# A change to a kernel

A Trainium2 kernel in raw Bass. Each change is traced through the code before it is run; then its result is given, and at the end why.

## The inputs

From the reference program:

~~~python
kernel_name = 'mk_gnn_resnorm_d4_gnn_r32_3f2481'
~~~

The reference program's inputs, by name, type and shape:

~~~text
x: float32 [3125, 16]
src: int32 [100000]
dst: int32 [100000]
edge_attr_3: float32 [100000, 3]
edge_attr_48: float32 [100000, 48]
edge_attr_8: float32 [100000, 8]
edge_type_8: int32 [100000]
edge_weight: float32 [100000]
L0_gnn_W1: float32 [32, 16]
L0_gnn_b1: float32 [32]
L0_gnn_W2: float32 [16, 32]
L0_gnn_b2: float32 [16]
L1_gnn_W1: float32 [8, 16, 16]
L1_gnn_root1: float32 [16, 16]
L1_gnn_b1: float32 [16]
L1_gnn_W2: float32 [8, 16, 16]
L1_gnn_root2: float32 [16, 16]
L1_gnn_b2: float32 [16]
L2_gnn_fc0_w1: float32 [48, 48]
L2_gnn_fc0_b1: float32 [48]
L2_gnn_fc0_w2: float32 [48, 320]
L2_gnn_fc0_b2: float32 [320]
L2_gnn_fc1_w1: float32 [48, 48]
L2_gnn_fc1_b1: float32 [48]
L2_gnn_fc1_w2: float32 [48, 320]
L2_gnn_fc1_b2: float32 [320]
L2_gnn_bn0_gs: float32 [16]
L2_gnn_bn0_bs: float32 [16]
L2_gnn_bn0_gv: float32 [4]
L2_gnn_bn1_gs: float32 [16]
L2_gnn_bn1_bs: float32 [16]
L3_gnn_root_w: float32 [16, 16]
L3_gnn_root_b: float32 [16]
L3_gnn_edge_w: float32 [8, 256]
L3_gnn_edge_b: float32 [256]
~~~

## The kernel

This version passes the check below. Parts that the changes do not touch are left out, as marked.

~~~python
from contextlib import ExitStack
import numpy as np
import concourse.bass as bass
from concourse import mybir
NODES, EDGES = 3125, 100000
P = 125
HI = NODES // P
TILES = EDGES // P
G = 8
GROUPS = TILES // G
HALF = G // 2 * P
STEPS = GROUPS // 2
F = 16
HID = 32
REL = 8
D48 = 48
ND8 = 8
NV = 4
MSG2 = F + 3 * NV
W2 = 320
REL_COLS = REL * F + F
EDGE_COLS = (ND8 + 1) * F + F
T3 = (ND8 + 1) * F
KB = 4
KGROUPS = [(q * KB, min(KB, HI - q * KB)) for q in range((HI + KB - 1) // KB)]
LO_D, HI_D, LO_S, HI_S, WEIGHT, NORM, RX, RY, RZ, HITYPE = range(10)
NM = 10
SRC_COLS = 4 * HI
IX_SRC, IX_DST, IX_SRCREL = range(3)
PASSES = [
# ... lines 31 to 39 left out
FUNCS = ["rnorm", "dis", "ln0", "ln1_exp", "ln1_log", "ln1", "bn0", "bnv", "bn1", "ln2", "ln3"]
MIXES = ["rel1", "rel2", "edge"]
LN_EPS = 1e-5
def gnn_kernel(nc, x, src, dst, vec3, ea48t, ea8, etype, eweight, w1t, b1, w2t, b2, relw1, relb1, relw2, relb2,
               fc0w1, fc0b1, fc0w2, fc1w1, fc1b1, fc1w2, bn0gs, bn0bs, bn0gv, bn1gs, bn1bs, edgew, edgeb, out):
    f32, i32 = mybir.dt.float32, mybir.dt.int32
    ALU, ACT, X = mybir.AluOpType, mybir.ActivationFunctionType, mybir.AxisListType.X
    ctx = ExitStack()
    with ctx:
        def sb(name, shape, dt=f32):
            return ctx.enter_context(nc.sbuf_tensor(name, shape, dt))
        def sem(name):
            return ctx.enter_context(nc.semaphore(name))
        tab = {"gcn1": (NODES, F), "gcn2": (NODES, F), "rel1": (NODES * REL, F),
               "rel2": (NODES * REL, F), "ten1": (NODES, F), "ten2": (NODES, MSG2), "edge": (NODES, T3)}
        tab = {k: nc.dram_tensor(f"table_{k}", s, f32, kind="Internal").ap() for k, s in tab.items()}
        meta = sb("meta", [P, TILES, NM])
        index = sb("index", [P, 3, TILES], i32)
        ring_meta = sb("ring_meta", [P, 2, G, NM])
# ... lines 59 to 61 left out
        gathered = sb("gathered", [P, 2, G, T3])
        onehot = sb("onehot", [P, 2, G, P])
        distance = sb("distance", [P, 2, G, P])
        spread = sb("spread", [P, 2, G, HI * MSG2])
        hidden = sb("hidden", [2 * D48 + 1, 2, HALF])
        onehot_t = sb("onehot_t", [P, 2, HALF])
        ring_norm = sb("ring_norm", [P, 2, G])
        hot_hi = sb("hot_hi", [P, 2, G, HI])
        message = sb("message", [P, 2, G, MSG2])
        prod = sb("prod", [P, 2, G, W2])
        operand = sb("operand", [P, 2, G, F + NV])
        vprod = sb("vprod", [P, 2, G, 3 * NV])
        tsum = sb("tsum", [P, 2, G, F + NV])
# ... lines 75 to 92 left out
        bfc1 = [sb(f"bfc1_{n}", [2 * D48, 1]) for n in range(2)]
# ... lines 94 to 110 left out
        ps_acc = ctx.enter_context(nc.psum_tensor("ps_acc", [128, 2, 512], f32))
        ps_w = ctx.enter_context(nc.psum_tensor("ps_w", [128, 2, 2, 512], f32))
        ps_h = ctx.enter_context(nc.psum_tensor("ps_h", [128, 2, 512], f32))
# ... lines 114 to 153 left out
                if kind in ("tensor1", "tensor2"):
# ... lines 155 to 161 left out
        N_LOADS = 3 + 2 + 1 + 2 + 1 + len(brow) + 2 * 2 * 3 + KB * 5
        TABLE_ORDER = ["gcn1", "gcn2", "rel1", "rel2", "ten1", "ten2", "edge"]
        block = ctx.enter_context(nc.Block())
        @block.sync
        def _(sp):
            def load(to, of):
                sp.dma_start(to, of).then_inc(loaded, 16)
            load(src_i, src)
            load(dst_i, dst)
# ... lines 171 to 192 left out
            def store(name, of):
                sp.wait_ge(table_ready, TABLE_ORDER.index(name) + 1)
                sp.dma_start(tab[name].rearrange("(p h) c -> p h c", p=P), of).then_inc(stored[name], 16)
            for name, kind, ix, gcols, mcols, side in PASSES:
# ... lines 197 to 213 left out
                with sp.Fori(0, STEPS) as i:
                    for s in range(2):
                        sp.wait_ge(q.inputs_used, 2 * i + s + 1)
                        sp.wait_ge(q.onehot_ready, 2 * i + s + 1)
                        at = i * (2 * G) + s * G
# ... lines 219 to 221 left out
                        if kind in ("tensor1", "tensor2"):
                            sp.wait_ge(q.hidden_done, 2 * i + s + 1)
                            sp.dma_start(ring_ea48[:, s, :], ea48t[:, bass.ds(i * (2 * HALF) + s * HALF, HALF)]).then_inc(q.ea48_in[s], 16)
                        if kind == "edge":
                            sp.dma_start(ring_ea8[:, s, :, :], ea8[:, bass.ds(at, G), :]).then_inc(q.meta_in[s], 16)
                        sp.dma_start(ring_meta[:, s, :, :], meta[:, bass.ds(at, G), :]).then_inc(q.meta_in[s], 16)
                sp.wait_ge(q.inputs_used, GROUPS + 2)
                sp.wait_ge(q.onehot_ready, GROUPS + 2)
                if ix is not None:
# ... lines 231 to 235 left out
        def _(pool):
            nc.gpsimd.iota(iota_i[:, 0:256], [[1, 256]], base=0, channel_multiplier=0)
            nc.gpsimd.iota(iota_i[:, 256:257], [[1, 1]], base=0, channel_multiplier=1).then_inc(iota_made, 1)
            for name, kind, ix, gcols, mcols, side in PASSES:
# ... lines 240 to 244 left out
                with pool.Fori(0, STEPS) as i:
                    for s in range(2):
                        pool.wait_ge(q.index_in[s], 16 * (i + 1))
                        pool.sem_inc(gathers_begun, 1)
                        for j in range(G):
                            pool.indirect_dma_start(
                                gathered[:, s, j, 0:gcols], None, tab[name],
                                bass.IndirectOffsetOnAxis(ap=ring_index[:, s, j:j + 1], axis=0),
                                engine_sem=q.index_used if j == G - 1 else None,
                            ).then_inc(q.gather_in[s], 16)
        @block.scalar
        def _(act):
            def func(name, to, of, fn, **kw):
                n = FUNCS.index(name)
                act.wait_ge(func_asked, n + 1)
                nc.scalar.activation(to, of, fn, **kw).then_inc(func_done, 1)
            def mix(name, width):
                base = len(KGROUPS) * (1 + MIXES.index(name))
                for n, (h0, hn) in enumerate(KGROUPS):
                    act.wait_ge(mix_t, base + n + 1)
                    nc.scalar.copy(xt[0:hn * F, n % 2, :], ps_h[0:hn * F, n % 2, 0:P]).then_inc(mix_ts, 1)
                    act.wait_ge(mix_o, base + n + 1)
                    halves = 2 if hn == KB else 1
                    per = hn // halves
                    for u in range(halves):
                        last = nc.scalar.copy(mixed[:, h0 + u * per:h0 + (u + 1) * per, 0:width],
                                              ps_w[0:P, n % 2, u, 0:per * width].rearrange("p (h c) -> p h c", c=width))
                    last.then_inc(mix_os, 1)
            def onehot_part(q, i, s, side):
                act.wait_ge(q.meta_in[s], q.meta_dmas * 16 * (i + 1))
                act.wait_ge(q.spread_used, 2 * i + s + 1)
                lo = LO_S if side == "s" else LO_D
                for j in range(G):
                    last = nc.scalar.activation(distance[:, s, j, :], iota[:, 0:P], ACT.Abs,
                                                bias=ring_meta[:, s, j, lo:lo + 1], scale=-1.0)
                last.then_inc(distance_made, 1)
            n_groups = [0]
            def onehots(q, i, s, side):
                onehot_part(q, i, s, side)
                act.wait_ge(distance_made, 2 * i + s + 1 + n_groups[0])
                nc.scalar.activation(onehot[:, s, :, :], distance[:, s, :, :], ACT.Relu,
                                     bias=ones[:, 0:1], scale=-1.0).then_inc(q.onehot_ready, 1)
            func("rnorm", f_b, f_a, ACT.Sqrt)
            def onehot_pass(name, side):
                q = sems[name]
                act.sem_inc(q.onehot_ready, 2)
                with act.Fori(0, STEPS) as i:
                    for s in range(2):
                        onehots(q, i, s, side)
                n_groups[0] += GROUPS
            onehot_pass("count", "d")
            func("dis", cols[:, 2, :], cols[:, 1, :], ACT.Sqrt)
            q = sems["gcn1"]
            act.sem_inc(q.onehot_ready, 2)
            act.sem_inc(q.turned_in, 2)
            with act.Fori(0, STEPS) as i:
                for s in range(2):
                    onehots(q, i, s, "d")
                    for k in range(2):
                        act.wait_ge(q.turned, 4 * i + 2 * s + k + 1)
                        nc.scalar.copy(onehot_t[:, k, :], ps_h[0:P, k, 0:HALF]).then_inc(q.turned_in, 1)
            n_groups[0] += GROUPS
            for n, (h0, hn) in enumerate(KGROUPS):
                act.wait_ge(mix_t, n + 1)
                nc.scalar.copy(xt[0:hn * F, n % 2, :], ps_h[0:hn * F, n % 2, 0:P]).then_inc(mix_ts, 1)
                act.wait_ge(gcn_h, n + 1)
                nc.scalar.activation(ht[0:hn * HID, n % 2, :], ps_w[0:hn * HID, n % 2, 0, 0:P], ACT.Relu,
                                     bias=b1col[0:hn * HID, 0:1]).then_inc(gcn_hs, 1)
                act.wait_ge(mix_o, n + 1)
                nc.scalar.copy(t1[:, h0:h0 + hn, 0:F],
                               ps_w[0:P, n % 2, 1, 0:hn * F].rearrange("p (h c) -> p h c", c=F)).then_inc(mix_os, 1)
            onehot_pass("gcn2", "d")
            func("ln0", cols[:, 2, :], cols[:, 1, :], ACT.Sqrt)
# ... lines 318 to 320 left out
            onehot_pass("rel2", "d")
            func("ln1_exp", t1[:, :, 0:F], acc[:, :, 0:F], ACT.Exp)
            func("ln1_log", cols[:, 2, :], cols[:, 1, :], ACT.Ln)
            func("ln1", cols[:, 2, :], cols[:, 1, :], ACT.Sqrt)
            for n, name in enumerate(("ten1", "ten2")):
                q = sems[name]
                act.sem_inc(q.onehot_ready, 2)
                with act.Fori(0, STEPS) as i:
                    for s in range(2):
                        act.wait_ge(q.hidden_done, 2 * i + s + 1 + 2)
                        nc.scalar.activation(hidden[0:2 * D48, s, :], ps_h[0:2 * D48, s, 0:HALF],
                                             ACT.Relu, bias=bfc1[n][:, 0:1]).then_inc(q.hidden_ready, 1)
                        onehots(q, i, s, "s")
                n_groups[0] += GROUPS
                if n == 0:
                    func("bn0", stat[:, 3, 0:F], stat[:, 2, 0:F], ACT.Sqrt)
                    func("bnv", stat[:, 3, 0:NV], stat[:, 2, 0:NV], ACT.Sqrt)
            func("bn1", stat[:, 3, 0:F], stat[:, 2, 0:F], ACT.Sqrt)
            func("ln2", cols[:, 2, :], cols[:, 1, :], ACT.Sqrt)
            mix("edge", EDGE_COLS)
            onehot_pass("edge", "d")
            func("ln3", cols[:, 2, :], cols[:, 1, :], ACT.Sqrt)
        @block.tensor
        def _(pe):
            def scatter_part(q, s, half, per, banks, first):
                for j in range(half * (G // 2), (half + 1) * (G // 2)):
                    for b in range(banks):
                        last = nc.tensor.matmul(ps_acc[0:P, b, 0:per], onehot[:, s, j, :],
                                                spread[:, s, j, b * per:(b + 1) * per],
                                                start=False, stop=False, skip_group_check=True)
                return last
            def open_sums(per, banks):
                for b in range(banks):
                    last = nc.tensor.matmul(ps_acc[0:P, b, 0:per], zeros[:, 0:P], zeros[:, 0:per],
                                            start=True, stop=False, skip_group_check=True)
                return last
            def close_sums(per, banks):
                for b in range(banks):
                    last = nc.tensor.matmul(ps_acc[0:P, b, 0:per], zeros[:, 0:P], zeros[:, 0:per],
                                            start=False, stop=True, skip_group_check=True)
                return last
            def mix(name, weights, width):
                base = len(KGROUPS) * (1 + MIXES.index(name))
                source = {"rel1": xs, "rel2": ya, "edge": xs}[name]
                pe.wait_ge(node_ready, 2 + MIXES.index(name))
                for n, (h0, hn) in enumerate(KGROUPS):
                    nc.tensor.transpose(ps_h[0:hn * F, n % 2, 0:P], source[:, h0:h0 + hn, :].rearrange("p h c -> p (h c)"),
                                        ident[:, :]).then_inc(mix_t, 1)
                    pe.wait_ge(mix_ts, base + n + 1)
                    if n >= 2:
                        pe.wait_ge(mix_os, base + n - 1)
                    halves = 2 if hn == KB else 1
                    per = hn // halves * width
                    for u in range(halves):
                        last = nc.tensor.matmul(ps_w[0:P, n % 2, u, 0:per], xt[0:hn * F, n % 2, :],
                                                weights[0:hn * F, u * per:(u + 1) * per], start=True, stop=True)
                    last.then_inc(mix_o, 1)
            def sum_over_partitions(n, width):
                pe.wait_ge(sums_asked, n + 1)
                nc.tensor.matmul(ps_h[0:P, 0, 0:width], ones[:, :], stat[:, 0, 0:width],
                                 start=True, stop=True).then_inc(sums_done, 1)
            pe.wait_ge(zeroed, 1)
            passes = 0
            for name, kind, ix, gcols, mcols, side in PASSES:
                q = sems[name]
                if passes:
                    pe.wait_ge(acc_read, passes)
                passes += 1
                banks = 2 if kind == "tensor1" else 1
                per = {"count": REL * HI + HI, "tensor1": HI * MSG2 // 2}.get(kind, HI * F)
# ... lines 391 to 396 left out
                if kind == "count":
                    open_sums(per, 1)
                    nc.tensor.matmul(ps_acc[0:P, 1, 0:SRC_COLS], zeros[:, 0:P], zeros[:, 0:SRC_COLS], start=True, stop=False,
                                     skip_group_check=True).then_inc(q.spread_used, 2)
                    with pe.Fori(0, STEPS) as i:
                        for s in range(2):
                            pe.wait_ge(q.onehot_ready, 2 * i + s + 1 + 2)
                            pe.wait_ge(q.spread_ready, 2 * i + s + 1)
                            for j in range(G):
                                nc.tensor.matmul(ps_acc[0:P, 0, 0:per], onehot[:, s, j, :], spread[:, s, j, 0:per],
                                                 start=False, stop=False, skip_group_check=True)
                                last = nc.tensor.matmul(ps_acc[0:P, 1, 0:SRC_COLS], spread[:, s, j, 256:256 + P],
                                                        spread[:, s, j, 400:400 + SRC_COLS],
                                                        start=False, stop=False, skip_group_check=True)
                            last.then_inc(q.spread_used, 1)
                    close_sums(per, 1)
                    nc.tensor.matmul(ps_acc[0:P, 1, 0:SRC_COLS], zeros[:, 0:P], zeros[:, 0:SRC_COLS], start=False, stop=True,
                                     skip_group_check=True).then_inc(q.sums_ready, 1)
                elif kind in ("scale", "edge", "scale_norm"):
                    open_sums(per, 1).then_inc(q.spread_used, 2)
                    with pe.Fori(0, STEPS) as i:
                        for s in range(2):
                            pe.wait_ge(q.onehot_ready, 2 * i + s + 1 + 2)
                            if kind == "scale_norm":
                                for k in range(2):
                                    pe.wait_ge(q.turned_in, 4 * i + 2 * s + k + 1)
                                    for j in range(4):
                                        last = nc.tensor.transpose(ps_h[0:P, k, j * P:(j + 1) * P],
                                                                   onehot[:, s, 4 * k + j, :], ident[:, :])
                                    last.then_inc(q.turned, 1)
                                for k in range(2):
                                    pe.wait_ge(q.turned_in, 4 * i + 2 * s + k + 1 + 2)
                                    pe.wait_ge(q.norms_used, 4 * i + 2 * s + k + 1)
                                    for j in range(4):
                                        last = nc.tensor.matmul(
                                            ps_w[0:P, k, j // 2, (j % 2) * 256:(j % 2) * 256 + REL * HI],
                                            onehot_t[:, k, j * P:(j + 1) * P], inv_rel[:, :], start=True, stop=True)
                                    last.then_inc(q.norms_ready, 1)
                            for half in range(2):
                                pe.wait_ge(q.spread_ready, 4 * i + 2 * s + half + 1)
                                last = scatter_part(q, s, half, per, 1, False)
                            last.then_inc(q.spread_used, 1)
                    close_sums(per, 1).then_inc(q.sums_ready, 1)
                else:
                    n = 0 if kind == "tensor1" else 1
                    def hidden_part(i, s):
                        pe.wait_ge(q.ea48_in[s], 16 * (i + 1))
                        pe.wait_ge(q.hidden_ready, 2 * i + s + 1)
                        nc.tensor.matmul(ps_h[0:2 * D48, s, 0:HALF], wfc1[n][:, :], ring_ea48[:, s, :],
                                         start=True, stop=True).then_inc(q.hidden_done, 1)
                    def weights_part(i, s, k):
                        pe.wait_ge(q.hidden_ready, 2 * i + s + 1 + 2)
                        for u in range(2):
                            pe.wait_ge(q.weights_used, 8 * i + 4 * s + 2 * k + u + 1)
                            for v in range(2):
                                j = 2 * u + v
                                last = nc.tensor.matmul(ps_w[0:P, u, v, 0:W2], hidden[:, s, j * P:(j + 1) * P],
                                                        wfc2[n][k][:, :], start=True, stop=True)
                            last.then_inc(q.weights_ready, 1)
                    def sums_part(i, s, half):
                        pe.wait_ge(q.onehot_ready, 2 * i + s + 1 + 2)
                        pe.wait_ge(q.spread_ready, 4 * i + 2 * s + half + 1)
                        return scatter_part(q, s, half, per, banks, False)
                    pe.sem_inc(q.hidden_done, 2)
                    open_sums(per, banks).then_inc(q.spread_used, 2)
                    hidden_part(0, 0)
                    weights_part(0, 0, 0)
                    weights_part(0, 0, 1)
                    with pe.Fori(0, STEPS - 1) as i:
                        for s in range(2):
                            nxt = (i, 1) if s == 0 else (i + 1, 0)
                            hidden_part(*nxt)
                            sums_part(i, s, 0)
                            weights_part(*nxt, 0)
                            sums_part(i, s, 1).then_inc(q.spread_used, 1)
                            weights_part(*nxt, 1)
                    i = STEPS - 1
                    hidden_part(i, 1)
                    sums_part(i, 0, 0)
                    weights_part(i, 1, 0)
                    sums_part(i, 0, 1).then_inc(q.spread_used, 1)
                    weights_part(i, 1, 1)
                    sums_part(i, 1, 0)
                    sums_part(i, 1, 1).then_inc(q.spread_used, 1)
                    close_sums(per, banks).then_inc(q.sums_ready, 1)
                if name == "gcn1":
                    pe.wait_ge(node_ready, 1)
                    for n, (h0, hn) in enumerate(KGROUPS):
                        nc.tensor.transpose(ps_h[0:hn * F, n % 2, 0:P],
                                            agg[:, h0:h0 + hn, :].rearrange("p h c -> p (h c)"),
                                            ident[:, :]).then_inc(mix_t, 1)
                        pe.wait_ge(mix_ts, n + 1)
                        if n >= 2:
                            pe.wait_ge(mix_os, n - 1)
                        nc.tensor.matmul(ps_w[0:hn * HID, n % 2, 0, 0:P], kw1[0:hn * F, 0:hn * HID],
                                         xt[0:hn * F, n % 2, :], start=True, stop=True).then_inc(gcn_h, 1)
                        pe.wait_ge(gcn_hs, n + 1)
                        nc.tensor.matmul(ps_w[0:P, n % 2, 1, 0:hn * F], ht[0:hn * HID, n % 2, :],
                                         kw2[0:hn * HID, 0:hn * F], start=True, stop=True).then_inc(mix_o, 1)
# ... lines 496 to 502 left out
        def _(dve):
            V = nc.vector
            n_chain = [0, 0]
            loop = [None, 0]
            def link(ins):
                n_chain[0] += 1
                ins.then_inc(vchain, 1)
                if loop[0] is None:
                    dve.wait_ge(vchain, n_chain[0])
                else:
                    dve.wait_ge(vchain, loop[0] * loop[1] + n_chain[0])
            def bc(ap, shape):
                return ap.broadcast_to(shape)
            def rows(name, width=F):
                return bc(brow[name][:, :].unsqueeze(1), [P, HI, width])
            def func(name):
                dve.sem_inc(func_asked, 1)
                dve.wait_ge(func_done, FUNCS.index(name) + 1)
            def tt(o, a, b, op):
                link(V.tensor_tensor(o, a, b, op))
            def ts(o, a, c1, c2, op0, op1=None):
                if op1 is None:
                    link(V.tensor_scalar(o, a, c1, None, op0))
                else:
                    link(V.tensor_scalar(o, a, c1, c2, op0, op1))
            def red(o, a, op=ALU.add):
                link(V.tensor_reduce(o, a, X, op))
            def colb(c, width=F):
                return bc(c.unsqueeze(2), [P, HI, width])
            def layer_norm(name, r):
                red(cols[:, 0, :], r)
                ts(cols[:, 0, :], cols[:, 0, :], 1.0 / F, None, ALU.mult)
                tt(r, r, colb(cols[:, 0, :]), ALU.subtract)
                tt(xs[:, :, :], r, r, ALU.mult)
                red(cols[:, 1, :], xs[:, :, :])
                ts(cols[:, 1, :], cols[:, 1, :], 1.0 / F, LN_EPS, ALU.mult, ALU.add)
                func(name)
                link(V.reciprocal(cols[:, 3, :], cols[:, 2, :]))
                tt(xs[:, :, :], r, colb(cols[:, 3, :]), ALU.mult)
            n_sums = [0]
            def total(to, of):
                w = of.shape[2]
                red(stat[:, 0, 0:w], of.rearrange("p h c -> p c h"))
                dve.sem_inc(sums_asked, 1)
                n_sums[0] += 1
                dve.wait_ge(sums_done, n_sums[0])
                link(V.tensor_copy(to, ps_h[0:P, 0, 0:w]))
            def batch_norm(name, r, scale, shift):
                sq = t1[:, :, 0:F]
                total(stat[:, 1, 0:F], r)
# ... lines 553 to 572 left out
            dve.wait_ge(loaded, 16 * N_LOADS)
            def split(raw, lo, hi):
                link(V.tensor_copy(f_a, raw))
                ts(i_a, f_a, 1.0 / HI, None, ALU.mult)
                link(V.tensor_copy(f_b, i_a))
                link(V.scalar_tensor_tensor(f_c, f_b, -float(HI), f_a, ALU.mult, ALU.add))
                ts(f_d, f_c, 0.0, None, ALU.is_lt)
                tt(f_b, f_b, f_d, ALU.subtract)
                link(V.scalar_tensor_tensor(f_c, f_d, float(HI), f_c, ALU.mult, ALU.add))
                ts(f_d, f_c, float(HI), None, ALU.is_ge)
                tt(meta[:, :, lo], f_b, f_d, ALU.add)
                link(V.scalar_tensor_tensor(meta[:, :, hi], f_d, -float(HI), f_c, ALU.mult, ALU.add))
# ... lines 585 to 600 left out
            dve.sem_inc(zeroed, 1)
            def hot(o, m, width):
                n = o.shape[1]
                return V.tensor_tensor(o, bc(iota[:, 0:width].unsqueeze(1), [P, n, width]),
                                       bc(m.unsqueeze(2), [P, n, width]), ALU.is_equal)
            LINKS = {"count": 2 * 4, "scale_norm": 2 * 3, "scale": 2 * 2, "edge": 2 * 4, "tensor1": 2 * 3, "tensor2": 2 * 4}
            passes = 0
            for name, kind, ix, gcols, mcols, side in PASSES:
                q = sems[name]
                dve.sem_inc(q.inputs_used, 2)
                if kind == "scale_norm":
                    dve.sem_inc(q.norms_used, 2)
                if kind == "count":
                    link(V.memset(spread[:, :, :, 400:400 + SRC_COLS], 0.0))
                if kind in ("tensor1", "tensor2"):
                    dve.sem_inc(q.weights_used, 2)
                    dve.sem_inc(q.hidden_ready, 2)
                start = n_chain[0]
                with dve.Fori(0, STEPS) as i:
                    loop[0], loop[1] = i, LINKS[kind]
                    for s in range(2):
                        m = ring_meta[:, s, :, :]
                        dve.wait_ge(q.meta_in[s], (32 if kind == "edge" else 16) * (i + 1))
                        dve.wait_ge(q.spread_used, 2 * i + s + 1)
                        hi = HI_S if side == "s" else HI_D
                        if kind == "count":
                            hot(spread[:, s, :, 0:REL * HI], m[:, :, HITYPE], REL * HI)
                            link(hot(spread[:, s, :, 256:256 + P], m[:, :, LO_S], P))
                            link(hot(spread[:, s, :, 400:400 + HI], m[:, :, HI_S], HI))
                            link(hot(hot_hi[:, s, :, :], m[:, :, HI_D], HI))
                            link(V.tensor_tensor(spread[:, s, :, REL * HI:REL * HI + HI], hot_hi[:, s, :, :],
                                                 bc(m[:, :, WEIGHT:WEIGHT + 1], [P, G, HI]), ALU.mult))
                            dve.sem_inc(q.spread_ready, 1)
                            dve.sem_inc(q.inputs_used, 1)
                            continue
                        link(hot(hot_hi[:, s, :, :], m[:, :, hi], HI))
                        dve.wait_ge(q.gather_in[s], 16 * G * (i + 1))
                        g = gathered[:, s, :, 0:gcols]
                        if kind in ("scale", "scale_norm"):
                            by = WEIGHT if name in ("gcn1", "gcn2") else NORM
                            link(V.tensor_tensor(message[:, s, :, 0:F], g, bc(m[:, :, by:by + 1], [P, G, F]), ALU.mult))
                            if kind == "scale":
                                dve.sem_inc(q.inputs_used, 1)
                        elif kind == "edge":
                            pr = prod[:, s, :, 0:ND8 * F].rearrange("p g (k o) -> p g k o", o=F)
                            tt(pr, g[:, :, 0:ND8 * F].rearrange("p g (k o) -> p g k o", o=F),
                               bc(ring_ea8[:, s, :, :].unsqueeze(3), [P, G, ND8, F]), ALU.mult)
                            red(tsum[:, s, :, 0:F], pr.rearrange("p g k o -> p g o k"))
                            tt(message[:, s, :, 0:F], tsum[:, s, :, 0:F], g[:, :, ND8 * F:T3], ALU.add)
                            dve.sem_inc(q.inputs_used, 1)
                        else:
                            if kind == "tensor1":
                                op = g
                                nj, ni = F + NV, F
                            else:
                                nj, ni = F, F + NV
                                V.tensor_copy(operand[:, s, :, 0:F], g[:, :, 0:F])
                                tt(vprod[:, s, :, :].rearrange("p g (j c) -> p g j c", c=3),
                                   g[:, :, F:MSG2].rearrange("p g (j c) -> p g j c", c=3),
                                   bc(m[:, :, RX:RZ + 1].unsqueeze(2), [P, G, NV, 3]), ALU.mult)
                                red(operand[:, s, :, F:F + NV], vprod[:, s, :, :].rearrange("p g (j c) -> p g j c", c=3))
                                op = operand[:, s, :, :]
                            for u in range(4):
                                dve.wait_ge(q.weights_ready, 8 * i + 4 * s + u + 1)
                                V.tensor_tensor(
                                    prod[:, s, 2 * u:2 * u + 2, :].rearrange("p g (j i) -> p g j i", i=ni),
                                    ps_w[0:P, u % 2, :, 0:W2].rearrange("p g (j i) -> p g j i", i=ni),
                                    bc(op[:, 2 * u:2 * u + 2, :].unsqueeze(2), [P, 2, nj, ni]),
                                    ALU.mult).then_inc(q.weights_used, 1)
                            dve.wait_ge(q.weights_used, 8 * i + 4 * s + 4 + 2)
                            to = tsum if kind == "tensor1" else message
                            red(to[:, s, :, 0:nj], prod[:, s, :, :].rearrange("p g (j i) -> p g j i", i=ni))
                            if kind == "tensor1":
                                V.tensor_copy(message[:, s, :, 0:F], tsum[:, s, :, 0:F])
                                tt(message[:, s, :, F:MSG2].rearrange("p g (j c) -> p g j c", c=3),
                                   bc(tsum[:, s, :, F:F + NV].unsqueeze(3), [P, G, NV, 3]),
                                   bc(m[:, :, RX:RZ + 1].unsqueeze(2), [P, G, NV, 3]), ALU.mult)
                            dve.sem_inc(q.inputs_used, 1)
                        banks = 2 if kind == "tensor1" else 1
                        w = mcols // banks
                        for half in range(2):
                            t = slice(half * G // 2, (half + 1) * G // 2)
                            for b in range(banks):
                                last = V.tensor_tensor(
                                    spread[:, s, t, b * HI * w:(b + 1) * HI * w].rearrange("p g (h c) -> p g h c", c=w),
                                    bc(hot_hi[:, s, t, :].unsqueeze(3), [P, G // 2, HI, w]),
                                    bc(message[:, s, t, b * w:(b + 1) * w].unsqueeze(2), [P, G // 2, HI, w]), ALU.mult)
                            last.then_inc(q.spread_ready, 1)
                        if kind == "scale_norm":
                            for k in range(2):
                                dve.wait_ge(q.norms_ready, 4 * i + 2 * s + k + 1)
                                for j in range(4):
                                    last = V.scalar_tensor_tensor(
                                        prod[:, s, 4 * k + j, 0:REL * HI], iota[:, 0:REL * HI],
                                        m[:, 4 * k + j, HITYPE:HITYPE + 1],
                                        ps_w[0:P, k, j // 2, (j % 2) * 256:(j % 2) * 256 + REL * HI],
                                        ALU.is_equal, ALU.mult, accum_out=ring_norm[:, s, 4 * k + j:4 * k + j + 1])
                                last.then_inc(q.norms_used, 1)
                            dve.wait_ge(q.norms_used, 4 * i + 2 * s + 2 + 2)
                            link(V.tensor_copy(meta[:, bass.ds(i * (2 * G) + s * G, G), NORM],
                                               ring_norm[:, s, :]))
                            dve.sem_inc(q.inputs_used, 1)
                    per_turn = n_chain[0] - start
                assert per_turn == LINKS[kind], (kind, per_turn)
                n_chain[0] = start + per_turn * STEPS
                loop[0] = None
                dve.wait_ge(q.sums_ready, 1)
                if kind == "count":
                    link(V.tensor_copy(inv_rel[:, :], ps_acc[0:P, 0, 0:REL * HI]))
                    ts(cols[:, 0, :], ps_acc[0:P, 0, REL * HI:REL * HI + HI], 1.0, None, ALU.add)
                    ts(inv_src[:, :], ps_acc[0:P, 1, 0:HI], 1.0, None, ALU.max)
                    dve.sem_inc(acc_read, 1)
                    ts(inv_rel[:, :], inv_rel[:, :], 1.0, None, ALU.max)
# ... lines 714 to 801 left out
def kernel(x, src, dst, edge_attr_3, edge_attr_48, edge_attr_8, edge_type_8, edge_weight, L0_gnn_W1, L0_gnn_b1,
# ... lines 803 to 808 left out
    A = np.asarray
    def per_edge(a):
        a = A(a)
        return a.reshape((P, TILES) + a.shape[1:])
    def relations(w, root):
        return np.concatenate([A(w).transpose(1, 0, 2).reshape(F, REL * F), A(root)], axis=1)
    def tensor_weights(w2, b2, i2, o1):
        w = np.concatenate([A(w2), A(b2)[None, :]], axis=0)
        a = w[:, :F * F].reshape(D48 + 1, F, F)
        b = w[:, F * F:].reshape(D48 + 1, i2, o1)
        both = np.concatenate([a, b], axis=2 if i2 == F else 1)
        return both.transpose(0, 2, 1).reshape(D48 + 1, W2)
    edge_i = np.concatenate([A(L3_gnn_edge_w), A(L3_gnn_edge_b)[None, :]], axis=0).reshape(ND8 + 1, F, F)
    edge_i = edge_i.transpose(2, 0, 1).reshape(F, T3)
    arrays = {
# ... lines 824 to 827 left out
        "w1t": A(L0_gnn_W1).T, "b1": np.tile(A(L0_gnn_b1), KB)[:, None], "w2t": A(L0_gnn_W2).T, "b2": A(L0_gnn_b2),
        "relw1": relations(L1_gnn_W1, L1_gnn_root1), "relb1": A(L1_gnn_b1),
        "relw2": relations(L1_gnn_W2, L1_gnn_root2), "relb2": A(L1_gnn_b2),
        "fc0w1": A(L2_gnn_fc0_w1), "fc0b1": np.tile(A(L2_gnn_fc0_b1), 2)[:, None],
        "fc0w2": tensor_weights(L2_gnn_fc0_w2, L2_gnn_fc0_b2, F, NV),
        "fc1w1": A(L2_gnn_fc1_w1), "fc1b1": np.tile(A(L2_gnn_fc1_b1), 2)[:, None],
# ... lines 834 to 840 left out
    args = [nc.dram_tensor(f"in_{k}", v.shape, mybir.dt.from_np(v.dtype), kind="ExternalInput").ap()
            for k, v in arrays.items()]
    result = nc.dram_tensor("result", (P, HI, F), mybir.dt.float32, kind="ExternalOutput").ap()
# ... lines 844 to 847 left out
~~~

## The check

Each version is built for the chip and then run in the instruction-level simulator with its race detector on. The run must end, and the outputs must be finite and agree with the reference within bounds. A version can fail by a data race, a semaphore race, a deadlock, NaN or inf, wrong values, a read of memory that it has not written, or a refusal by the build. The simulator fills memory that was never written with NaN and refuses most reads of bytes that still belong to an earlier tile.

## Change 1, to the kernel above

~~~diff
--- before.py
+++ after.py
@@ -324,13 +324,19 @@
             func("ln1", cols[:, 2, :], cols[:, 1, :], ACT.Sqrt)
             for n, name in enumerate(("ten1", "ten2")):
                 q = sems[name]
+                def relu_part(i, s):
+                    act.wait_ge(q.hidden_done, 2 * i + s + 1 + 2)
+                    nc.scalar.activation(hidden[0:2 * D48, s, :], ps_h[0:2 * D48, s, 0:HALF],
+                                         ACT.Relu, bias=bfc1[n][:, 0:1]).then_inc(q.hidden_ready, 1)
                 act.sem_inc(q.onehot_ready, 2)
-                with act.Fori(0, STEPS) as i:
+                for s in range(2):
+                    relu_part(0, s)
+                with act.Fori(0, STEPS - 1) as i:
                     for s in range(2):
-                        act.wait_ge(q.hidden_done, 2 * i + s + 1 + 2)
-                        nc.scalar.activation(hidden[0:2 * D48, s, :], ps_h[0:2 * D48, s, 0:HALF],
-                                             ACT.Relu, bias=bfc1[n][:, 0:1]).then_inc(q.hidden_ready, 1)
                         onehots(q, i, s, "s")
+                        relu_part(i + 1, s)
+                for s in range(2):
+                    onehots(q, STEPS - 1, s, "s")
                 n_groups[0] += GROUPS
                 if n == 0:
                     func("bn0", stat[:, 3, 0:F], stat[:, 2, 0:F], ACT.Sqrt)
@@ -401,7 +407,7 @@
                     with pe.Fori(0, STEPS) as i:
                         for s in range(2):
                             pe.wait_ge(q.onehot_ready, 2 * i + s + 1 + 2)
-                            pe.wait_ge(q.spread_ready, 2 * i + s + 1)
+                            pe.wait_ge(q.spread_ready, 4 * i + 2 * s + 2 + 4)
                             for j in range(G):
                                 nc.tensor.matmul(ps_acc[0:P, 0, 0:per], onehot[:, s, j, :], spread[:, s, j, 0:per],
                                                  start=False, stop=False, skip_group_check=True)
@@ -433,7 +439,7 @@
                                             onehot_t[:, k, j * P:(j + 1) * P], inv_rel[:, :], start=True, stop=True)
                                     last.then_inc(q.norms_ready, 1)
                             for half in range(2):
-                                pe.wait_ge(q.spread_ready, 4 * i + 2 * s + half + 1)
+                                pe.wait_ge(q.spread_ready, 4 * i + 2 * s + half + 1 + 4)
                                 last = scatter_part(q, s, half, per, 1, False)
                             last.then_inc(q.spread_used, 1)
                     close_sums(per, 1).then_inc(q.sums_ready, 1)
@@ -455,29 +461,28 @@
                             last.then_inc(q.weights_ready, 1)
                     def sums_part(i, s, half):
                         pe.wait_ge(q.onehot_ready, 2 * i + s + 1 + 2)
-                        pe.wait_ge(q.spread_ready, 4 * i + 2 * s + half + 1)
+                        pe.wait_ge(q.spread_ready, 4 * i + 2 * s + half + 1 + 4)
                         return scatter_part(q, s, half, per, banks, False)
                     pe.sem_inc(q.hidden_done, 2)
                     open_sums(per, banks).then_inc(q.spread_used, 2)
                     hidden_part(0, 0)
                     weights_part(0, 0, 0)
+                    hidden_part(0, 1)
                     weights_part(0, 0, 1)
+                    weights_part(0, 1, 0)
                     with pe.Fori(0, STEPS - 1) as i:
                         for s in range(2):
                             nxt = (i, 1) if s == 0 else (i + 1, 0)
-                            hidden_part(*nxt)
+                            hidden_part(i + 1, s)
+                            weights_part(*nxt, 1)
                             sums_part(i, s, 0)
-                            weights_part(*nxt, 0)
+                            weights_part(i + 1, s, 0)
                             sums_part(i, s, 1).then_inc(q.spread_used, 1)
-                            weights_part(*nxt, 1)
                     i = STEPS - 1
-                    hidden_part(i, 1)
-                    sums_part(i, 0, 0)
-                    weights_part(i, 1, 0)
-                    sums_part(i, 0, 1).then_inc(q.spread_used, 1)
                     weights_part(i, 1, 1)
-                    sums_part(i, 1, 0)
-                    sums_part(i, 1, 1).then_inc(q.spread_used, 1)
+                    for s in range(2):
+                        sums_part(i, s, 0)
+                        sums_part(i, s, 1).then_inc(q.spread_used, 1)
                     close_sums(per, banks).then_inc(q.sums_ready, 1)
                 if name == "gcn1":
                     pe.wait_ge(node_ready, 1)
@@ -615,77 +620,100 @@
                 if kind in ("tensor1", "tensor2"):
                     dve.sem_inc(q.weights_used, 2)
                     dve.sem_inc(q.hidden_ready, 2)
+                dve.sem_inc(q.spread_ready, 4)
+                side_hi = HI_S if side == "s" else HI_D
+                banks = 2 if kind == "tensor1" else 1
+                w = mcols // banks
+                tensor = kind in ("tensor1", "tensor2")
+                nj, ni = (F + NV, F) if kind == "tensor1" else (F, F + NV)
+                def expand(i, s, half):
+                    if half == 0:
+                        dve.wait_ge(q.spread_used, 2 * i + s + 1)
+                    t = slice(half * G // 2, (half + 1) * G // 2)
+                    for b in range(banks):
+                        last = V.tensor_tensor(
+                            spread[:, s, t, b * HI * w:(b + 1) * HI * w].rearrange("p g (h c) -> p g h c", c=w),
+                            bc(hot_hi[:, s, t, :].unsqueeze(3), [P, G // 2, HI, w]),
+                            bc(message[:, s, t, b * w:(b + 1) * w].unsqueeze(2), [P, G // 2, HI, w]), ALU.mult)
+                    last.then_inc(q.spread_ready, 1)
+                def prepare(i, s):
+                    dve.wait_ge(q.meta_in[s], q.meta_dmas * 16 * (i + 1))
+                    dve.wait_ge(q.spread_ready, 4 * i + 2 * s + 4)
+                    link(hot(hot_hi[:, s, :, :], ring_meta[:, s, :, side_hi], HI))
+                    if kind != "count":
+                        dve.wait_ge(q.gather_in[s], 16 * G * (i + 1))
+                    if kind == "tensor2":
+                        g = gathered[:, s, :, 0:gcols]
+                        V.tensor_copy(operand[:, s, :, 0:F], g[:, :, 0:F])
+                        tt(vprod[:, s, :, :].rearrange("p g (j c) -> p g j c", c=3),
+                           g[:, :, F:MSG2].rearrange("p g (j c) -> p g j c", c=3),
+                           bc(ring_meta[:, s, :, RX:RZ + 1].unsqueeze(2), [P, G, NV, 3]), ALU.mult)
+                        red(operand[:, s, :, F:F + NV], vprod[:, s, :, :].rearrange("p g (j c) -> p g j c", c=3))
+                def multiply(i, s, k):
+                    op = gathered[:, s, :, 0:F] if kind == "tensor1" else operand[:, s, :, :]
+                    for u in (2 * k, 2 * k + 1):
+                        dve.wait_ge(q.weights_ready, 8 * i + 4 * s + u + 1)
+                        V.tensor_tensor(
+                            prod[:, s, 2 * u:2 * u + 2, :].rearrange("p g (j i) -> p g j i", i=ni),
+                            ps_w[0:P, u % 2, :, 0:W2].rearrange("p g (j i) -> p g j i", i=ni),
+                            bc(op[:, 2 * u:2 * u + 2, :].unsqueeze(2), [P, 2, nj, ni]),
+                            ALU.mult).then_inc(q.weights_used, 1)
+                def finish(i, s):
+                    dve.wait_ge(q.weights_used, 8 * i + 4 * s + 4 + 2)
+                    to = tsum if kind == "tensor1" else message
+                    red(to[:, s, :, 0:nj], prod[:, s, :, :].rearrange("p g (j i) -> p g j i", i=ni))
+                    if kind == "tensor1":
+                        V.tensor_copy(message[:, s, :, 0:F], tsum[:, s, :, 0:F])
+                        tt(message[:, s, :, F:MSG2].rearrange("p g (j c) -> p g j c", c=3),
+                           bc(tsum[:, s, :, F:F + NV].unsqueeze(3), [P, G, NV, 3]),
+                           bc(ring_meta[:, s, :, RX:RZ + 1].unsqueeze(2), [P, G, NV, 3]), ALU.mult)
+                    dve.sem_inc(q.inputs_used, 1)
+                if tensor:
+                    prepare(0, 0)
+                    multiply(0, 0, 0)
+                    multiply(0, 0, 1)
+                    finish(0, 0)
                 start = n_chain[0]
-                with dve.Fori(0, STEPS) as i:
+                turns = STEPS - 1 if tensor else STEPS
+                with dve.Fori(0, turns) as i:
                     loop[0], loop[1] = i, LINKS[kind]
                     for s in range(2):
+                        if tensor:
+                            nxt = (i, 1) if s == 0 else (i + 1, 0)
+                            prepare(*nxt)
+                            multiply(*nxt, 0)
+                            expand(i, s, 0)
+                            multiply(*nxt, 1)
+                            expand(i, s, 1)
+                            finish(*nxt)
+                            continue
+                        prepare(i, s)
                         m = ring_meta[:, s, :, :]
-                        dve.wait_ge(q.meta_in[s], (32 if kind == "edge" else 16) * (i + 1))
-                        dve.wait_ge(q.spread_used, 2 * i + s + 1)
-                        hi = HI_S if side == "s" else HI_D
+                        g = gathered[:, s, :, 0:gcols]
                         if kind == "count":
+                            dve.wait_ge(q.spread_used, 2 * i + s + 1)
                             hot(spread[:, s, :, 0:REL * HI], m[:, :, HITYPE], REL * HI)
                             link(hot(spread[:, s, :, 256:256 + P], m[:, :, LO_S], P))
                             link(hot(spread[:, s, :, 400:400 + HI], m[:, :, HI_S], HI))
-                            link(hot(hot_hi[:, s, :, :], m[:, :, HI_D], HI))
                             link(V.tensor_tensor(spread[:, s, :, REL * HI:REL * HI + HI], hot_hi[:, s, :, :],
                                                  bc(m[:, :, WEIGHT:WEIGHT + 1], [P, G, HI]), ALU.mult))
-                            dve.sem_inc(q.spread_ready, 1)
+                            dve.sem_inc(q.spread_ready, 2)
                             dve.sem_inc(q.inputs_used, 1)
                             continue
-                        link(hot(hot_hi[:, s, :, :], m[:, :, hi], HI))
-                        dve.wait_ge(q.gather_in[s], 16 * G * (i + 1))
-                        g = gathered[:, s, :, 0:gcols]
-                        if kind in ("scale", "scale_norm"):
-                            by = WEIGHT if name in ("gcn1", "gcn2") else NORM
-                            link(V.tensor_tensor(message[:, s, :, 0:F], g, bc(m[:, :, by:by + 1], [P, G, F]), ALU.mult))
-                            if kind == "scale":
-                                dve.sem_inc(q.inputs_used, 1)
-                        elif kind == "edge":
+                        if kind == "edge":
                             pr = prod[:, s, :, 0:ND8 * F].rearrange("p g (k o) -> p g k o", o=F)
                             tt(pr, g[:, :, 0:ND8 * F].rearrange("p g (k o) -> p g k o", o=F),
                                bc(ring_ea8[:, s, :, :].unsqueeze(3), [P, G, ND8, F]), ALU.mult)
                             red(tsum[:, s, :, 0:F], pr.rearrange("p g k o -> p g o k"))
                             tt(message[:, s, :, 0:F], tsum[:, s, :, 0:F], g[:, :, ND8 * F:T3], ALU.add)
+                        else:
+                            by = WEIGHT if name in ("gcn1", "gcn2") else NORM
+                            link(V.tensor_tensor(message[:, s, :, 0:F], g, bc(m[:, :, by:by + 1], [P, G, F]),
+                                                 ALU.mult))
+                        if kind != "scale_norm":
                             dve.sem_inc(q.inputs_used, 1)
-                        else:
-                            if kind == "tensor1":
-                                op = g
-                                nj, ni = F + NV, F
-                            else:
-                                nj, ni = F, F + NV
-                                V.tensor_copy(operand[:, s, :, 0:F], g[:, :, 0:F])
-                                tt(vprod[:, s, :, :].rearrange("p g (j c) -> p g j c", c=3),
-                                   g[:, :, F:MSG2].rearrange("p g (j c) -> p g j c", c=3),
-                                   bc(m[:, :, RX:RZ + 1].unsqueeze(2), [P, G, NV, 3]), ALU.mult)
-                                red(operand[:, s, :, F:F + NV], vprod[:, s, :, :].rearrange("p g (j c) -> p g j c", c=3))
-                                op = operand[:, s, :, :]
-                            for u in range(4):
-                                dve.wait_ge(q.weights_ready, 8 * i + 4 * s + u + 1)
-                                V.tensor_tensor(
-                                    prod[:, s, 2 * u:2 * u + 2, :].rearrange("p g (j i) -> p g j i", i=ni),
-                                    ps_w[0:P, u % 2, :, 0:W2].rearrange("p g (j i) -> p g j i", i=ni),
-                                    bc(op[:, 2 * u:2 * u + 2, :].unsqueeze(2), [P, 2, nj, ni]),
-                                    ALU.mult).then_inc(q.weights_used, 1)
-                            dve.wait_ge(q.weights_used, 8 * i + 4 * s + 4 + 2)
-                            to = tsum if kind == "tensor1" else message
-                            red(to[:, s, :, 0:nj], prod[:, s, :, :].rearrange("p g (j i) -> p g j i", i=ni))
-                            if kind == "tensor1":
-                                V.tensor_copy(message[:, s, :, 0:F], tsum[:, s, :, 0:F])
-                                tt(message[:, s, :, F:MSG2].rearrange("p g (j c) -> p g j c", c=3),
-                                   bc(tsum[:, s, :, F:F + NV].unsqueeze(3), [P, G, NV, 3]),
-                                   bc(m[:, :, RX:RZ + 1].unsqueeze(2), [P, G, NV, 3]), ALU.mult)
-                            dve.sem_inc(q.inputs_used, 1)
-                        banks = 2 if kind == "tensor1" else 1
-                        w = mcols // banks
-                        for half in range(2):
-                            t = slice(half * G // 2, (half + 1) * G // 2)
-                            for b in range(banks):
-                                last = V.tensor_tensor(
-                                    spread[:, s, t, b * HI * w:(b + 1) * HI * w].rearrange("p g (h c) -> p g h c", c=w),
-                                    bc(hot_hi[:, s, t, :].unsqueeze(3), [P, G // 2, HI, w]),
-                                    bc(message[:, s, t, b * w:(b + 1) * w].unsqueeze(2), [P, G // 2, HI, w]), ALU.mult)
-                            last.then_inc(q.spread_ready, 1)
+                        expand(i, s, 0)
+                        expand(i, s, 1)
                         if kind == "scale_norm":
                             for k in range(2):
                                 dve.wait_ge(q.norms_ready, 4 * i + 2 * s + k + 1)
@@ -702,8 +730,18 @@
                             dve.sem_inc(q.inputs_used, 1)
                     per_turn = n_chain[0] - start
                 assert per_turn == LINKS[kind], (kind, per_turn)
-                n_chain[0] = start + per_turn * STEPS
+                n_chain[0] = start + per_turn * turns
                 loop[0] = None
+                if tensor:
+                    i = STEPS - 1
+                    prepare(i, 1)
+                    multiply(i, 1, 0)
+                    expand(i, 0, 0)
+                    multiply(i, 1, 1)
+                    expand(i, 0, 1)
+                    finish(i, 1)
+                    expand(i, 1, 0)
+                    expand(i, 1, 1)
                 dve.wait_ge(q.sums_ready, 1)
                 if kind == "count":
                     link(V.tensor_copy(inv_rel[:, :], ps_acc[0:P, 0, 0:REL * HI]))
~~~

### Trace

**Step 1. The diff, hunk by hunk.**
- Hunk 1 (scalar, ten1/ten2): `relu_part` is split out. Two relus are peeled, the loop becomes STEPS - 1 turns, two onehots trail. Touches `hidden`, `ps_h` banks 0/1, `hidden_done`, `hidden_ready`, `onehot_ready`, `distance_made`.
- Hunk 2 (tensor, count): the `spread_ready` wait becomes `4 * i + 2 * s + 2 + 4`.
- Hunk 3 (tensor, scale/edge/scale_norm): the `spread_ready` wait gains 4.
- Hunk 4 (tensor, ten1/ten2): the wait in `sums_part` gains 4; hidden parts run two groups ahead, weights parts about one and a half.
- Hunk 5 (vector): `spread_ready` is pre-incremented by 4. `expand`, `prepare`, `multiply`, `finish` are defined; a tensor prologue and rotated loop are added. `meta_dmas` replaces the constant, and `g` is formed before the count branch. Touches `hot_hi`, `message`, `prod`, `operand`, `vprod`, `tsum`, `spread`, `gathered`.
- Hunk 6 (vector): `n_chain` is advanced by `turns`; tensor epilogue.

**Step 2. Scalar relus.** With g = 2i + s, relu g waits `hidden_done` >= g + 3. The PE pre-increments by 2, so g + 3 means that hidden matmul g is complete. Could relu g + 2 overwrite `hidden[:, s]` while weights of g still read it? PE order is hidden 0, weights (0,k0), hidden 1, weights (0,k1), weights (1,k0), then per turn g: hidden g+2, weights (g+1,k1), sums (g,0), weights (g+2,k0), sums (g,1). Weights (g,k1) is issued in turn g - 1, or in the prologue for g = 0, so ahead of hidden g + 2. The Trainium skill's tensor engine page says matmuls complete in program order. Closed by `pe.wait_ge(q.hidden_done`'s counterpart, `act.wait_ge(q.hidden_done, 2 * i + s + 1 + 2)`.

The scalar engine's final trips: loop i = STEPS - 2 makes relus up to 2 * STEPS - 1 = GROUPS - 1, and the tail makes the last two onehots. Totals are GROUPS each, so `n_groups[0] += GROUPS` stays right.

**Step 3. PE hidden parts.** Hidden g waits `hidden_ready` >= g + 1; the vector engine pre-increments by 2, so relu g - 2 has read bank s of `ps_h`. Weights g wait g + 3, which is relu g. The weights sequence numbers 8i + 4s + 2k + u rise in order 0,1,2,3,4,5, then 6,7 in turn 0: monotone, matching `weights_used`. The tail gives weights (GROUPS - 1, k1) and sums of the last two groups. Counts agree.

**Step 4. Count pass.** The vector side pre-increments 4 and adds 2 per group, so after group g the value is 2g + 6. The PE waits 4i + 2s + 6 = 2g + 6. First trip 6, second 8, last 2(GROUPS - 1) + 6. Agrees. In `prepare`, the vector engine waits 2g + 4: group 0 needs 4 (held), group 1 needs 6 (after group 0). Links per group: hot_hi, 256, 400, product = 4, matching LINKS of 2 * 4. The write of `spread` follows its `spread_used` wait. The statements `g = gathered[:, s, :, 0:gcols]` and `w = mcols // banks` now run for count too; the PASSES rows are left out, so their legality there cannot be settled.

**Step 5. Scale, scale_norm, edge.** Group g: `prepare` waits 2g + 4, and both expands of g - 1 have given 4 + 2g. Met, because `expand(i, s, 0)` and `expand(i, s, 1)` of a group come before the next group's `prepare`. The PE half wait is 2g + half + 5, which is 4 + 2g + half + 1: exact. `message` is linked before `expand` reads it. `expand` half 0 waits `spread_used` >= g + 1, so sums g - 2 are finished. Links: scale 2, scale_norm 3, edge 4, as in LINKS. `q.meta_dmas * 16` is the value the scalar engine already uses for the same semaphore, and the edge pass shows two increments of `meta_in`.

**Step 6. Tensor passes, buffers first.** `multiply` reads `prod` slots and `gathered`, and `inputs_used` is raised in `finish`, after those reads and the linked ones. `expand` reads only `hot_hi` and `message`. Links per group: tensor1 hot, red, tt = 3; tensor2 hot, tt, red, red = 4. The prologue runs before `start` is taken, so the loop base is right.

**Step 7. Tensor passes, the wait at the head of `prepare`.** `dve.wait_ge(q.spread_ready, 4 * i + 2 * s + 4)` serves the reuse of `hot_hi[:, s]`. Is the value reachable in the rotated order? Printed increments of `spread_ready`: the initial 4, and one at the end of each `expand`. Values by hand for ten1:
- Start: 4.
- Prologue `prepare(0, 0)`: needs 4. Met. `multiply`, `finish` of group 0 raise `weights_used` and `inputs_used`, not `spread_ready`. Value stays 4.
- Loop i = 0, s = 0: `nxt = (0, 1)`. `prepare(*nxt)` needs 0 + 2 + 4 = 6.
- The increments that would give 5 and 6 come from `expand(i, s, 0)` and `expand(i, s, 1)` of group 0, printed after `prepare(*nxt)` on the same vector queue.

Does another engine raise it? The printed PE, scalar and SP lines only wait on it or never name it. PE lines 391 to 396 are left out, but the old exact waits 2g + half + 1 fitted vector increments alone. A wait on the vector sequencer holds everything behind it, so neither expand is reached.

For a general turn the need is 2(g + 1) + 4 = 2g + 6 while only 2g + 4 can have been given. The reuse of `hot_hi` two groups back would require only 2g + 4. The gap is two at every trip, the epilogue's `prepare(i, 1)` included.

**Step 8. What the others do.** The PE works on to the first `sums_part(0, 0, 0)` at the latest, which needs `spread_ready` 5 while it is 4, or stops earlier at weights (0,1,·) waiting on `weights_used`. The scalar engine needs further `hidden_done`. SP needs `inputs_used` from `finish(0, 1)`. None can release the vector engine.

**Step 9. Weighing.** The passes count, gcn1, gcn2, rel1 and rel2 run first and their counts close. The sole open point there is the unseen `gcols` and `mcols` of count. In ten1 the vector engine waits for 6 with 4 reached, on every schedule. The forecast is a deadlock at the first loop trip of ten1.

Verdict before the run: it deadlocks (chance of passing: 2 in 100).

### Result

The version deadlocked.

~~~text
DeadlockException: Deadlock detected!
simulate(): machine quiescent with 15 timeline(s) still parked — deadlock:
  Core 0: DVE waits for an instruction of its own.
  The program has branches, so an instruction said to be still to come may never run.
  Core 0: DVE is stuck at I-3151 (TensorTensor, kernel.py:609): ten1_spread_ready (Sem196) is 4 and must be >= 6. DVE I-3176 (TensorTensor, kernel.py:634) would add 1, but comes 9 instructions after this wait, on the same engine; 7 more instructions would add to it.
  Core 0: SP is stuck at I-397 (EventSemaphore, just before kernel.py:221): ten1_inputs_used (Sem194) is 3 and must be >= 4. DVE I-3199 (EventSemaphore, just before kernel.py:609) would add 1, but comes 22 instructions after I-3151, where DVE is stuck; 2 more instructions would add to it.
  Core 0: PL is stuck at I-860 (EventSemaphore, just before kernel.py:250): ten1_index_in1 (Sem190) is 16 and must be >= 32. SP I-404 (DMACopy, kernel.py:221) adds 16 on each pass of its loop, and SP is stuck in that loop at I-397.
  Core 0: PE is stuck at I-2116 (Matmult, kernel.py:459): ten1_w
~~~

## Trying a fix

Step 7 found this fault: at I-3151 DVE's ten1_spread_ready is 4 and must be >= 6 in `prepare(0, 1)`, while I-3176, in `expand(0, 0, 0)`, comes 9 instructions later on DVE. A tensor `prepare` needs only group g - 2 expanded, which is 2g + 2.

~~~diff
--- before.py
+++ after.py
@@ -639,5 +639,5 @@
                 def prepare(i, s):
                     dve.wait_ge(q.meta_in[s], q.meta_dmas * 16 * (i + 1))
-                    dve.wait_ge(q.spread_ready, 4 * i + 2 * s + 4)
+                    dve.wait_ge(q.spread_ready, 4 * i + 2 * s + (2 if tensor else 4))
                     link(hot(hot_hi[:, s, :, :], ring_meta[:, s, :, side_hi], HI))
                     if kind != "count":
~~~

For tensor group g the wait becomes 2g + 2, exactly the initial 4 plus two increments for each group through g - 2, so loop and epilogue reach it. Those expands are the last readers of `hot_hi[:, s]` and `message[:, s]` before reuse. The other passes keep their wait. The rotated PE, scalar and vector orders recount without a cycle. The remaining risk is a race or an unseen count in the tensor or edge passes, which the deadlock hid. Chance of passing: 88 in 100.

The patched version passed the check.

The run confirms that the new threshold is reachable and race-free in the simulator; the version was not run on a chip. The patch cures the fault and gives up no part of the change. "exactly the initial 4 plus two increments for each group" does not fit group 0, which asks for 2 while 4 is there. The other passes still wait for group g - 1, although their `[:, s]` slots too need only g - 2.

## Why change 1 failed

The rule that decides the case comes from the code and the message: a wait must not need an increment that its own in-order stream issues later. Before the change `dve.wait_ge(q.spread_used, 2 * i + s + 1)` stood ahead of the write of `hot_hi`, and it counted only groups through g - 2. A chip would hang too (not run). The Trainium skill's page on debugging hangs names unsatisfiable semaphore waits as a usual cause.

The trace in hindsight. The trace's forecast was right, and step 7 decided it.

Step 2 closes with "`pe.wait_ge(q.hidden_done`'s counterpart", but no PE wait on `hidden_done` is printed. The PE raises it with `pe.sem_inc(q.hidden_done, 2)` and `.then_inc(q.hidden_done, 1)`.

Step 6 says "`multiply` reads `prod` slots". It writes `prod` and reads `ps_w` and `gathered` or `operand`.

Step 8 left two stops open. Weights (0,1,k1) first needs `weights_used` 7 against 2 + 4 = 6, before the first `sums_part`, so that is the likely stop of the PE.

The pass of the patched version settles the open count-pass operands of steps 4 and 9 for the build and simulator.

To carry over. When a loop is software-pipelined so that one group's preparation precedes the previous group's last stage on the same engine, recompute each semaphore threshold for the group whose buffer slot is really reused, and check at the first trip that the value is reachable before the wait.
